# A change to a kernel

A Trainium2 kernel in raw Bass. Each change is traced through the code before it is run; then its result is given, and at the end why.

## The inputs

From the reference program:

~~~python
kernel_name = 'mk_flamingo_gated_d2_seqx_r4_20b055'
~~~

The reference program's inputs, by name, type and shape:

~~~text
x: float32 [8, 256, 512]
ctx_2048: float32 [8, 256, 512]
mask_SxS2_bc0: bool [256, 256]
mask_BxS2_bk0: bool [8, 256]
g_xattn: float32 [2]
g_ffn: float32 [2]
L0_xattn_Wq: float32 [512, 512]
L0_xattn_bq: float32 [512]
L0_xattn_Wk: float32 [128, 512]
L0_xattn_bk: float32 [128]
L0_xattn_Wv: float32 [128, 512]
L0_xattn_bv: float32 [128]
L0_xattn_Wo: float32 [512, 512]
L0_xattn_bo: float32 [512]
L0_ffn_w_fc: float32 [2048, 512]
L0_ffn_w_proj: float32 [512, 2048]
L1_xattn_Wq: float32 [512, 512]
L1_xattn_Wg: float32 [512, 512]
L1_xattn_bg: float32 [512]
L1_xattn_Wkv: float32 [1024, 512]
L1_xattn_Wo: float32 [512, 512]
L1_ffn_w12: float32 [8, 512, 512]
L1_ffn_w3: float32 [8, 512, 256]
L1_ffn_router_w: float32 [8, 512]
L1_ffn_expert_bias: float32 [8]
L1_ffn_sw1: float32 [2048, 512]
L1_ffn_sw2: float32 [2048, 512]
L1_ffn_sw3: float32 [512, 2048]
~~~

## The kernel

This version passes the check below. Parts that the changes do not touch are left out, as marked.

~~~python
from contextlib import ExitStack
import concourse.bass as bass
from concourse import mybir
F32 = mybir.dt.float32
F16 = mybir.dt.float16
U8 = mybir.dt.uint8
I32 = mybir.dt.int32
ALU = mybir.AluOpType
ACT = mybir.ActivationFunctionType
AX_X = mybir.AxisListType.X
P = 128
B, S, D = 8, 256, 512
# ... lines 13 to 15 left out
H0, G0, HD0 = 32, 8, 16
# ... lines 17 to 19 left out
FS, E, FR = 2048, 8, 256
TOP = 2
NT = (B * S * TOP - E) // P + E
CH = 256
# ... lines 24 to 34 left out
def flamingo(nc, a, out, phases="ABCD"):
    with ExitStack() as ctx:
        used = {}
        def sb(name, shape, dt=F32, stack=None):
            used[name] = used.get(name, 0) + 1
            name = name if used[name] == 1 else f"{name}_{used[name]}"
            return (stack or ctx).enter_context(nc.sbuf_tensor(name, shape, dt))
# ... lines 42 to 59 left out
        bank = [ctx.enter_context(nc.psum_tensor(f"bank{i}", [P, 512], F32)) for i in range(8)]
# ... lines 61 to 91 left out
        def three(out_ap, lhi, llo, rhi, rlo, first, last_one):
            nc.tensor.matmul(out_ap, lhi, rhi, start=first, stop=False)
# ... lines 94 to 105 left out
        l_ch, l_var, l_rstd, l_nm, l_half = (sem("l_" + n) for n in ("chain", "var", "rstd", "nmean", "half"))
# ... lines 107 to 127 left out
        def ln_moments(dve, kind, b):
# ... lines 129 to 137 left out
            nc.vector.tensor_scalar(n_ve[:, l % 2, :], n_mv[:, l % 2, :, 1], 1e-5, None, ALU.add).then_inc(l_var, 1)
# ... lines 139 to 142 left out
        def ln_mean(dve, kind, b):
            l = nth[(kind, b)]
            dve.wait_ge(l_rstd, l + 1)
            nc.vector.scalar_tensor_tensor(out=n_mean[:, l % 2, :], in0=n_mv[:, l % 2, :, 0], scalar=-1.0,
                                           in1=n_rstd[:, l % 2, :], op0=ALU.mult, op1=ALU.mult).then_inc(l_nm, 1)
# ... lines 148 to 228 left out
def phase_a(nc, a, env):
    sem, bank, bank16, X, ident, ident16, tg = (env[k] for k in (
        "sem", "bank", "bank16", "X", "ident", "ident16", "tg"))
# ... lines 232 to 235 left out
    def sb(name, shape, dt=F32):
        return env["sb"](name, shape, dt, stack=st)
    KV = G0 * HD0
    NEG, ONE = 3 * HD0, 3 * HD0 + 1
# ... lines 240 to 268 left out
    blow = sb("a_blow", [1, NB], F16)
    ones2 = sb("a_ones2", [2, P], F16)
    bias_of = {"q": slice(0, D), "kv": slice(D, D + 2 * KV), "o": slice(D + 2 * KV, NB)}
    madd = sb("a_madd", [P, 2, S], F16)
    maddT = sb("a_maddT", [P, 2, S], F16)
    pad = sb("a_pad", [P, 2, B, 2])
    qs = sb("a_qs", [P, 2, H0, STK], F16)
    qT = sb("a_qT", [P, 2, H0 // 2, S], F16)
    ks = sb("a_ks", [P, 2, G0, 3, STK], F16)
    kn, kp = ks[:, :, :, 0, :], ks[:, :, :, 1, :]
    kT = sb("a_kT", [P, 2, 2 * G0, S], F16)
    VW = 2 * HD0 + 1
    vv = sb("a_v", [P, 3, 2, G0, VW], F16)
    mx = sb("a_mx", [P, 2, 2, 2, H0 // 4])
    nmx = sb("a_nmx", [P, 2, 2, H0 // 2], F16)
    nT = sb("a_nT", [H0 // 2, 2, 2 * P], F16)
    NP = 4
# ... lines 286 to 298 stand in the diff
    x_in = [sem(f"n_x{i}") for i in range(3)]
    c_in = [sem(f"n_c{i}") for i in range(2)]
    w_in, o_in, g_tr, g_hi, g_lo = (sem("g_" + n) for n in ("in", "wo_in", "tr", "hi", "lo"))
    o_hi, o_lo, o_tp = (sem("o_" + n) for n in ("hi", "lo", "turned"))
    n_ch, n_var, n_rstd, n_nm, n_nrm, n_half = (sem("n_" + n) for n in (
        "chain", "var", "rstd", "nmean", "normed", "half"))
    c_hi, c_lo, c_wr, x_hi, x_lo = (sem("n_" + n) for n in ("chi", "clo", "cwritten", "xhi", "xlo"))
    c_tp = [sem(f"n_cturned{i}") for i in range(2)]
    x_tp = [sem(f"n_xturned{i}") for i in range(2)]
    s_in = [sem(f"t_in{i}") for i in range(NST)]
    t_use, t_mag, t_part, t_tot, t_red, t_ch = (sem("t_" + n) for n in (
        "use", "mag", "part", "tot", "red", "chain"))
    t_tp = [sem(f"t_turned{i}") for i in range(2)]
    NS = 2 * G0 * 2
    LAG = 3
    BST, BAV, BS, BM = 0, 2, 4, 6
    PQ, PK = (10, 14), (12, 16)
# ... lines 316 to 322 stand in the diff
    CUT_AT = [1, 6, 11, 17, 23, 28]
    LAST_AT = [1, 3, 5, 7, 9, 11, 13, 15, 17, 19, 21, 23, 25, 27]
    def which(m):
        u = m % 16
        return u // 8, 4 * (m // 16) + 2 * (u // 4 % 2) + u % 2, u // 2 % 2
    def summed(b, n):
        if b < 4 and n in SUM_AT:
            return 8 * b + SUM_AT.index(n)
    def cut_piece(b, n):
        if 4 <= b < 7 and n in CUT_AT:
            return 6 * (b - 4) + CUT_AT.index(n)
        if b == 7 and n in LAST_AT:
            return 18 + LAST_AT.index(n)
    def xt_count(f):
        return 64 * (f // 2 + f % 2)
    def ct_count(f):
        return 64 * (f // 2 + 1)
# ... lines 340 to 352 left out
    with nc.Block() as block:
        @block.sync
        def _(sp):
# ... lines 356 to 386 left out
            def place_maxima(b, h):
                sp.wait_ge(ev["nc"], 2 * b + h + 1)
                for half in range(2):
                    r = 4 * HD0 * half + NEG
                    sp.dma_start(qT[r:r + 1, b % 2, 8 * h:8 * h + 8, :], nT[8 * half:8 * half + 8, h, :])\
# ... lines 392 to 427 left out
            for b in range(B):
# ... lines 429 to 431 left out
                for n in range(NS):
# ... lines 433 to 452 left out
        def _(pe):
            pe.sem_inc(ev["AV"], 4)
            def wait(n, b, count=1, per=1):
                pe.wait_ge(ev[n], b * per + count)
# ... lines 457 to 464 left out
            def q_of(b, tt):
# ... lines 466 to 472 left out
                if tt == 0 and b >= 3:
                    wait("x0", b - 3)
                project(bank[BM][:, :], XTh, XTl, wqh, wql, b, tt, f"Q{tt}", "q")
            def kv_of(b, tt):
                if tt:
                    wait("lv0", b)
                else:
# ... lines 480 to 482 left out
                    if b >= 3:
                        wait("x1", b - 3)
# ... lines 485 to 508 left out
            def scores(b, par, m):
                tt, g, half = which(m)
                bk = bank[BS + m % 2]
                wait("M", b, m + 1, NS)
# ... lines 513 to 515 left out
                if half == 0:
                    nc.tensor.matmul(bk[:, :].rearrange("p (r k) -> p r k", r=2), ident16[:, :],
                                     madd[:, tt, :].unsqueeze(1).broadcast_to([P, 2, S]), start=True, stop=True)
                for r in range(2):
                    last = nc.tensor.matmul(bk[:, r * S:(r + 1) * S], qT[:, par, 2 * g + r, tt * P:(tt + 1) * P],
                                            kT[:, par, 2 * g + half, :], start=False, stop=True,
                                            skip_group_check=True)
                last.then_inc(ev["S"], 1)
            def turn_maxima(b, h):
                wait("nm", b, h + 1, 2)
                for tt in range(2):
                    last = nc.tensor.transpose(bank16(BM)[0:H0 // 2, tt * P:(tt + 1) * P], nmx[:, h, tt, :], ident16[:, :])
                last.then_inc(ev["nt"], 1)
            def turned_scores(b, par, n):
                g, half, kc = n // 4, n // 2 % 2, n % 2
                bk = bank[BST + n % 2]
                wait("E", b, n + 1, NS)
                if n % 16 == 0:
                    wait(f"ng{n // 16}", b, 32, 32)
                if half == 0:
                    nc.tensor.matmul(bk[:, :].rearrange("p (r k) -> p r k", r=2), ident16[:, :],
                                     maddT[:, kc, :].unsqueeze(1).broadcast_to([P, 2, S]), start=True, stop=True)
                nc.tensor.matmul(bk[:, :], kT[:, par, 2 * g + half, kc * P:(kc + 1) * P],
                                 qT[:, par, 2 * g:2 * g + 2, :].rearrange("p r q -> p (r q)"),
# ... lines 540 to 563 stand in the diff
                                                   ident[:, :])
                    last.then_inc(ev[f"To{tt}"], 1)
            def output(b, tt):
                if b == 0 and tt == 0:
                    pe.wait_ge(o_tp, 16 * 2 * KC)
                wait(f"lO{tt}", b)
                for k in range(KC):
                    env["three"](bank[BM + tt][:, :], oTh[:, tt, k, :], oTl[:, tt, k, :], woh[:, k, :], wol[:, k, :],
                                 k == 0, False)
                nc.tensor.matmul(bank[BM + tt][:, :], ones2[:, :], bias[:, bias_of["o"]], start=False,
                                 stop=True).then_inc(ev[f"O{tt}"], 1)
            for t in range(2):
                pe.wait_ge(n_nrm, t + 1)
                for k in range(KC):
                    last = nc.tensor.transpose(bank[t][:, k * P:(k + 1) * P], stage[:, t, k * P:(k + 1) * P], ident[:, :])
                last.then_inc(g_tr, 1)
            pe.wait_ge(w_in, 48)
# ... lines 581 to 610 left out
            for m in range(NS):
# ... lines 612 to 626 left out
            def body(b, par, more, more2):
# ... lines 628 to 632 left out
                for n in range(NS):
# ... lines 634 to 637 left out
                    if n >= LAG:
                        times_v(b, n - LAG)
                    elif b:
                        times_v(b - 1, NS + n - LAG)
# ... lines 642 to 655 left out
                    if b and n == OTURN:
# ... lines 657 to 659 left out
                        if b >= 2:
                            wait("x1", b - 2)
# ... lines 662 to 664 left out
                    if more and n == NEG0:
                        if more2:
                            wait("lq1", b + 2)
                        elif b:
                            wait("x0", b - 1)
# ... lines 670 to 682 left out
            for n in range(NS - LAG, NS):
# ... lines 684 to 688 left out
        def _(act):
            act.sem_inc(ev["E"], 2)
            def wait(n, b, count=1, per=1):
                act.wait_ge(ev[n], b * per + count)
            def high_q(b, tt):
# ... lines 694 to 696 left out
                nc.scalar.activation(qs[:, tt, :, 0:2 * HD0].rearrange("p h (r c) -> p h r c", r=2),
                                     bank[BM][:, :].rearrange("p (h c) -> p h c", h=H0).unsqueeze(2)
                                     .broadcast_to([P, H0, 2, HD0]), ACT.Copy, scale=HD0 ** -0.5)\
                  .then_inc(ev[f"hq{tt}"], 1)
            def high_kv(b, tt):
                wait(f"KV{tt}", b)
                if b:
                    wait("tk", b - 1, tt + 3, 4)
                k4 = bank[BM + 1][:, 0:KV].rearrange("p (g c) -> p g c", g=G0).unsqueeze(2).broadcast_to([P, G0, 2, HD0])
                p4, n4 = (t[:, tt, :, 0:3 * HD0].rearrange("p g (r c) -> p g r c", r=3)[:, :, 0:3:2, :] for t in (kp, kn))
                nc.scalar.activation(vv[:, b % 3, tt, :, 0:HD0], bank[BM + 1][:, KV:2 * KV].rearrange("p (g c) -> p g c", g=G0),
                                     ACT.Copy).then_inc(ev[f"hv{tt}"], 1)
                if b == 0:
                    act.wait_ge(k_ch, 2)
                nc.scalar.activation(ks[:, tt, :, 0:2, ONE], pad[:, tt, b:b + 1, :].broadcast_to([P, G0, 2]), ACT.Copy)
                nc.scalar.activation(p4, k4, ACT.Copy)
                nc.scalar.activation(n4, k4, ACT.Copy, scale=-1.0).then_inc(ev[f"hk{tt}"], 1)
            def take_maxima(b, h):
                wait("nt", b, h + 1, 2)
# ... lines 716 to 721 stand in the diff
                    nc.scalar.activation(oTh[:, tt], bank[BM + tt][:, :].rearrange("p (k c) -> p k c", k=KC), ACT.Copy)\
                      .then_inc(ev[f"hO{tt}"], 1)
            def normal(f, t):
                act.wait_ge(n_nm, f + 1)
                if f:
                    act.wait_ge(c_lo, 2 * f + 2)
                dst = fbuf[:, t, :] if f else stage[:, t, :]
                nc.scalar.activation(dst, X[:, 2 * f + t, :], ACT.Identity, bias=nmean[:, t:t + 1],
                                     scale=rstd[:, t:t + 1]).then_inc(n_nrm, 1)
            def absolute(i):
                act.wait_ge(s_in[i % NST], 16 * (i // NST) + 16)
                if i >= 2:
                    act.wait_ge(t_use, i - 1)
                nc.scalar.activation(tern[:, i % 2, :], stage[:, i % NST, :], ACT.Abs,
                                     accum_out=part[:, i:i + 1]).then_inc(t_use, 1)
            def sign(i):
                act.wait_ge(t_mag, i + 1)
# ... lines 739 to 745 left out
            nc.scalar.activation(bias[0:1, :], brow[:, :], ACT.Copy).then_inc(k_bhi, 1)
            normal(0, 0)
            normal(0, 1)
            for g in range(8):
# ... lines 750 to 755 left out
                    dst, src = wkvh[:, 2 * (g - 6):2 * (g - 6) + 2, :], bank[g][:, :].rearrange("p (k c) -> p k c", k=2)
                nc.scalar.activation(dst, src, ACT.Copy).then_inc(g_hi, 1)
            for tt in range(2):
                high_q(0, tt)
                high_kv(0, tt)
            normal(1, 0)
            normal(1, 1)
            for tt in range(2):
                high_q(1, tt)
                high_kv(1, tt)
            take_maxima(0, 0)
            normal(2, 0)
            normal(2, 1)
            take_maxima(0, 1)
            def body(b, par, more, more2):
                for n in range(NS):
                    wait("ST", b, n + 1, NS)
                    act.wait_ge(ev["AV"], b * NS + n + 1)
# ... lines 774 to 779 stand in the diff
                        sign(cut_piece(b, n))
                    if b and n == NEG1:
                        take_maxima(b, 1)
                    if b and n == OTURN:
                        high_output(b - 1)
                    if more and n == NEG0:
                        take_maxima(b + 1, 0)
                    if b + 3 < B and n in (11, 13):
                        normal(b + 3, (n - 11) // 2)
                    if not more2:
                        continue
                    for tt in range(2):
                        if n == PQ[tt] + 1:
                            high_q(b + 2, tt)
# ... lines 794 to 799 stand in the diff
            pool.sem_inc(ev["L"], 2)
            nc.gpsimd.memset(mhalf[:, :], -0.5).then_inc(n_half, 1)
            nc.gpsimd.memset(ones[:, :], 1.0).then_inc(n_half, 1)
            nc.gpsimd.memset(unround[:, :], -ROUND).then_inc(n_half, 1)
            pool.wait_ge(n_half, 3)
            def deviation(f):
                pool.wait_ge(n_var, f + 1)
                nc.gpsimd.tensor_tensor(rstd[:, :], ve[:, :], mhalf[:, :], ALU.pow).then_inc(n_rstd, 1)
            def ctx_high(f, t):
                pool.wait_ge(c_in[t], 16 * f + 16)
                if f >= 2:
                    pool.wait_ge(x_tp[(f - 1) % 2], xt_count(f - 1))
                elif f:
                    pool.wait_ge(c_tp[0], ct_count(0))
                    pool.wait_ge(c_wr, 64)
                nc.gpsimd.tensor_copy(fcut[:, t, 0, :], fbuf[:, t, :]).then_inc(c_hi, 1)
            def ctx_low(f, t):
# ... lines 817 to 851 left out
            FRONT = {2: (ctx_high, 0), 4: (ctx_low, 0), 7: (ctx_high, 1), 9: (ctx_low, 1),
                     14: (x_high, 0), 16: (x_low, 0), 19: (x_high, 1), 21: (x_low, 1)}
            def body(b, par, more, more2):
                for n in range(NS):
                    pool.wait_ge(ev["E"], b * NS + n + 3)
                    nc.gpsimd.tensor_tensor(pl[:, n % NP, :], prob[:, n % 2, :], ph[:, n % NP, :],
                                            ALU.subtract).then_inc(ev["L"], 1)
                    if b + 3 < B:
                        if n == 5:
                            deviation(b + 3)
                        if n in FRONT:
                            part_of, t = FRONT[n]
                            part_of(b + 3, t)
            bodies(body)
        @block.vector
        def _(dve):
            for n, credit in (("ON", 2), ("M", 2)):
# ... lines 869 to 875 stand in the diff
                if f < 3:
                    dve.wait_ge(x_in[f], 16)
                if f:
                    dve.wait_ge(n_nrm, 2 * f)
                for t in range(2):
                    last = nc.vector.bn_stats(stats[:, t, :], X[:, 2 * f + t, :])
                nlink(last)
                nc.vector.memset(hold[:, :], 0.0)
                for t in range(2):
                    last = nc.vector.bn_aggr(mv[:, t, :], stats[:, t, :])
                nlink(last)
                nc.vector.tensor_scalar(ve[:, :], mv[:, :, 1], 1e-5, None, ALU.add).then_inc(n_var, 1)
            def mean(f):
                dve.wait_ge(n_rstd, f + 1)
                nc.vector.scalar_tensor_tensor(out=nmean[:, :], in0=mv[:, :, 0], scalar=-1.0, in1=rstd[:, :],
                                               op0=ALU.mult, op1=ALU.mult).then_inc(n_nm, 1)
            def magnitude(i):
# ... lines 893 to 895 left out
                nc.vector.tensor_scalar(stage[:, l % NST, :], stage[:, l % NST, :], scale[:, 2 + m:3 + m], ROUND,
                                        ALU.mult, ALU.add).then_inc(t_mag, 1)
            def scales():
                dve.wait_ge(t_tot, 1)
                tlink(nc.vector.tensor_scalar(scale[:, 0:2], bank[BM + 1][:, 0:2], 1.0 / (F0 * D), None, ALU.mult))
                tlink(nc.vector.tensor_scalar(scale[:, 4:6], scale[:, 0:2], 1e-6, None, ALU.add))
                tlink(nc.vector.reciprocal(scale[:, 2:4], scale[:, 4:6]))
                nc.vector.tensor_tensor(scale[:, 6:7], scale[:, 1:2], tg[:, 2:3], ALU.mult).then_inc(t_red, 1)
            def low_q(b, tt):
                wait(f"hq{tt}", b)
                nc.vector.scalar_tensor_tensor(out=qs[:, tt, :, 2 * HD0:3 * HD0],
                                               in0=bank[BM][:, :].rearrange("p (h c) -> p h c", h=H0), scalar=HD0 ** -0.5,
                                               in1=qs[:, tt, :, 0:HD0], op0=ALU.mult, op1=ALU.subtract)\
                  .then_inc(ev[f"lq{tt}"], 1)
            def low_kv(b, tt):
                wait(f"hk{tt}", b)
                k3 = bank[BM + 1][:, 0:KV].rearrange("p (g c) -> p g c", g=G0)
                nc.vector.tensor_tensor(kn[:, tt, :, HD0:2 * HD0], kp[:, tt, :, 0:HD0], k3, ALU.subtract)
                nc.vector.tensor_tensor(kp[:, tt, :, HD0:2 * HD0], k3, kp[:, tt, :, 0:HD0],
                                        ALU.subtract).then_inc(ev[f"lk{tt}"], 1)
                wait(f"hv{tt}", b)
                nc.vector.tensor_tensor(vv[:, b % 3, tt, :, HD0 + 1:VW],
                                        bank[BM + 1][:, KV:2 * KV].rearrange("p (g c) -> p g c", g=G0),
                                        vv[:, b % 3, tt, :, 0:HD0], ALU.subtract).then_inc(ev[f"lv{tt}"], 1)
            def take(b, tt, h, what):
                dst, src, n, c = (qT, BM, "tq", "cq") if what == "q" else (kT, BM + 1, "tk", "ck")
                wait(n, b, 2 * h + tt + 1, 4)
                nc.vector.tensor_copy(dst[:, b % 2, 8 * h:8 * h + 8, tt * P:(tt + 1) * P],
                                      bank16(src).rearrange("p (j q) -> p j q", j=8)).then_inc(ev[c], 1)
            def maxima(b, m):
                tt, g, half = which(m)
                h = m // 16
                wait("S", b, m + 1, NS)
                nc.vector.tensor_reduce(mx[:, h, tt, half, 2 * (g % 4):2 * (g % 4) + 2],
                                        bank[BS + m % 2][:, :].rearrange("p (r k) -> p r k", r=2), AX_X, ALU.max)\
                  .then_inc(ev["M"], 1)
                if m % 16 == 15:
                    wait("M", b, m + 3, NS)
                    if b:
                        wait("nt", b - 1, h + 1, 2)
# ... lines 936 to 951 stand in the diff
                    wait(f"hO{tt}", b)
                    nc.vector.tensor_tensor(oTl[:, tt], bank[BM + tt][:, :].rearrange("p (k c) -> p k c", k=KC),
                                            oTh[:, tt], ALU.subtract).then_inc(ev[f"lO{tt}"], 1)
            def residual(b):
                for tt in range(2):
                    wait(f"O{tt}", b)
                    nc.vector.scalar_tensor_tensor(out=X[:, 2 * b + tt, :], in0=bank[BM + tt][:, :], scalar=tg[:, 0:1],
                                                   in1=X[:, 2 * b + tt, :], op0=ALU.mult, op1=ALU.add)\
                      .then_inc(ev[f"x{tt}"], 1)
            klink = Chain(dve, k_ch)
            nc.vector.memset(qs[:, :, :, :], 0.0)
            nc.vector.memset(ks[:, :, :, :, :], 0.0)
            klink(nc.vector.memset(mx[:, :, :, :, :], 0.0))
            nc.vector.memset(qs[:, :, :, ONE:ONE + 1], 1.0)
            nc.vector.memset(kp[:, :, :, NEG:NEG + 1], 1.0)
            nc.vector.memset(kn[:, :, :, NEG:NEG + 1], -1.0)
            nc.vector.memset(vv[:, :, :, :, HD0:HD0 + 1], 1.0)
# ... lines 969 to 985 left out
            nc.vector.tensor_scalar(padf[:, :], pad8[:, :], MASKED, None, ALU.mult).then_inc(k_pad, 1)
            nc.vector.tensor_scalar(madd[:, :, :], m8[:, :, :], MASKED, None, ALU.mult).then_inc(k_m, 1)
            dve.wait_ge(k_tr, 1)
            nc.vector.tensor_scalar(pad[:, :, :, 0], bank[0][:, 0:2 * B].rearrange("p (t b) -> p t b", t=2), -1.0, None,
                                    ALU.mult)
# ... lines 991 to 1002 left out
            for m in range(NS):
                if m == 4:
                    moments(2)
                if m == 8:
                    mean(2)
                if m in (4, 12):
                    low_q(1, m // 8)
                if m in (8, 16):
                    low_kv(1, m // 8 - 1)
                if m in (21, 25):
                    take(1, (m - 21) // 4, 0, "q")
                if m in (23, 27):
                    take(1, (m - 23) // 4, 0, "k")
                maxima(0, m)
            def body(b, par, more, more2):
                link = Chain(dve, ev["ch"], b * PER)
                if b == 4:
# ... lines 1020 to 1028 stand in the diff
                        residual(b - 1)
                    if b + 3 < B and n == 4:
                        moments(b + 3)
                    if b + 3 < B and n == 8:
                        mean(b + 3)
                    if cut_piece(b, n) is not None:
                        magnitude(cut_piece(b, n))
                    if more:
                        maxima(b + 1, n)
                        if TURN1 <= n < TURN1 + 4:
                            take(b + 1, (n - TURN1) // 2, 1, "qk"[(n - TURN1) % 2])
                    if not more2:
                        continue
                    for tt in range(2):
                        if n == PQ[tt] + 1:
                            low_q(b + 2, tt)
                        if n == PK[tt] + 1:
                            low_kv(b + 2, tt)
                    if TURN0 <= n < TURN0 + 4:
                        take(b + 2, (n - TURN0) // 2, 0, "qk"[(n - TURN0) % 2])
                old[0] = link
                if b == 3:
                    dve.wait_ge(t_use, NPIECE)
# ... lines 1052 to 1058 stand in the diff
def phase_b(nc, a, env):
    sem, bank, X, ident, tg = (env[k] for k in ("sem", "bank", "X", "ident", "tg"))
    wfc, wpj, scale, fx, fcut, cwh, cwl = (env[k] for k in ("wfc", "wpj", "scale", "fx", "fcut", "cwh", "cwl"))
    xch, xcl, CTh, CTl, c_ct, ctx_hi, ctx_lo = (env[k] for k in ("xch", "xcl", "CTh", "CTl", "c_ct", "ctx_hi", "ctx_lo"))
    st = ExitStack()
    def sb(name, shape, dt=F32):
        return env["sb"](name, shape, dt, stack=st)
    NH = F0 // D
    HC = F0 // P
    LEAD = 4
    XTh = sb("b_xTh", [P, KC, LEAD * P], F16)
    XTl = sb("b_xTl", [P, KC, LEAD * P], F16)
    fstats = sb("b_fstats", [P, LEAD, 6])
    fmv = sb("b_fmv", [P, LEAD, 2])
    fve = sb("b_fve", [P, LEAD, 2])
    frs = sb("b_frs", [P, LEAD, 2, 2])
    fq = sb("b_fq", [P, LEAD, 3])
# ... lines 1076 to 1095 left out
    b_mh, b_ch, f_var, f_rs, f_nm, f_xn, f_cl, f_hi, f_lo = (sem("bf_" + n) for n in (
        "half", "chain", "var", "rstd", "nmean", "normed", "clipped", "hi", "lo"))
# ... lines 1098 to 1104 left out
    with nc.Block() as block:
# ... lines 1106 to 1195 left out
        def _(act):
# ... lines 1197 to 1213 left out
            def high(n):
# ... lines 1215 to 1217 left out
                for g in range(NH):
                    cols = slice(g * D, (g + 1) * D)
                    nc.scalar.activation(hcut[:, n % 2, 0, cols], h32[:, n % 2, cols], ACT.Copy).then_inc(b_hi, 1)
            def high_weight(g):
                w, k = group(g)
                act.wait_ge(w_tr, g + 1)
                nc.scalar.activation(cwh[:, w, k, :], bank[6 + g % 2][:, :], ACT.Copy).then_inc(w_hi, 1)
# ... lines 1225 to 1317 left out
        def _(dve):
            link = Chain(dve, b_ch)
            def front_moments(f, v):
# ... lines 1321 to 1326 left out
                nc.vector.tensor_scalar(fve[:, s, v:v + 1], fmv[:, s, 1:2], (1e-5, 1e-6)[v], None,
                                        ALU.add).then_inc(f_var, 1)
            def front_mean(f, v):
                s = f % LEAD
                dve.wait_ge(f_rs, 2 * f + v + 1) if f >= LEAD else dve.wait_ge(f_rs, LEAD * v + f + 1)
                nc.vector.scalar_tensor_tensor(out=frs[:, s, v, 1:2], in0=fmv[:, s, 0:1], scalar=-1.0,
                                               in1=frs[:, s, v, 0:1], op0=ALU.mult, op1=ALU.mult).then_inc(f_nm, 1)
            def clip(x, q):
                link(nc.vector.tensor_reduce(q[:, 0:1], x, AX_X, ALU.max, apply_absolute_value=True))
                nc.vector.tensor_scalar(q[:, 1:2], q[:, 0:1], WITHIN, None, ALU.mult)
                link(nc.vector.tensor_scalar(q[:, 2:3], q[:, 0:1], -WITHIN, None, ALU.mult))
# ... lines 1338 to 1347 left out
            def moments(n):
                nc.vector.memset(hold[:, :], 0.0)
                link(nc.vector.bn_aggr(mv[:, n % 2, :], stats[:, n % 2, :, :].rearrange("p h s -> p (h s)")))
                nc.vector.tensor_scalar(ve[:, n % 2:n % 2 + 1], mv[:, n % 2, 1:2], 1e-6, None, ALU.add).then_inc(b_var, 1)
            def mean(n):
                dve.wait_ge(b_rs, n + 1)
                nc.vector.scalar_tensor_tensor(out=rs[:, n % 2, 1:2], in0=mv[:, n % 2, 0:1], scalar=-1.0,
                                               in1=rs[:, n % 2, 0:1], op0=ALU.mult, op1=ALU.mult).then_inc(b_nm, 1)
# ... lines 1356 to 1358 left out
            def result(n):
                dve.wait_ge(b_dn, n + 1)
                nc.vector.scalar_tensor_tensor(out=X[:, n, :], in0=bank[ACC + n % 2][:, :], scalar=scale[:, 6:7],
                                               in1=X[:, n, :], op0=ALU.mult, op1=ALU.add).then_inc(b_out, 1)
# ... lines 1363 to 1420 left out
def phase_c(nc, a, env):
    sem, bank, X, ident, tg = (env[k] for k in ("sem", "bank", "X", "ident", "tg"))
# ... lines 1423 to 1426 left out
    def sb(name, shape, dt=F32):
        return env["sb"](name, shape, dt, stack=st)
    WQ, WG, WK, WV, WO = range(5)
    GPH = P // HD1
    VW, AW = P + 1, P + GPH
# ... lines 1432 to 1436 left out
    vv = sb("c_v", [P, 2, KC, VW])
# ... lines 1438 to 1446 left out
    names = ("K0", "K1", "V0", "V1", "Q0", "Q1", "G0", "G1",
             "eK0", "eK1", "eQ0", "eQ1", "tG0", "tG1", "cV0", "cV1", "lG0", "lG1",
             "pK0", "pK1", "pQ0", "pQ1",
             "SUM", "mSUM", "ATT0", "ATT1", "fATT0", "fATT1", "OG0", "OG1", "hO", "lO", "tO0", "tO1", "O0", "O1",
             "X0", "X1", "ch")
    ev = {n: sem("c_" + n) for n in names}
# ... lines 1453 to 1459 left out
    with nc.Block() as block:
        @block.sync
        def _(sp):
            sp.dma_start(bg[:, :], env["row"](a["L1_xattn_bg"])).then_inc(c_in, 16)
            def turn_output(b):
                if b:
                    sp.wait_ge(ev["O1"], b)
# ... lines 1467 to 1507 left out
        def _(pool):
            nc.gpsimd.memset(vv[:, :, :, P:VW], 1.0).then_inc(c_one, 1)
# ... lines 1510 to 1530 left out
        def _(pe):
            pe.wait_ge(c_one, 1)
            def wait(n, b):
                pe.wait_ge(ev[n], b + 1)
# ... lines 1535 to 1550 left out
            for b in range(B):
# ... lines 1552 to 1564 left out
                for c in range(KC):
                    dst = bank[0][:, c * VW:(c + 1) * VW] if c < 3 else bank[1][:, 0:VW]
                    for tt in range(2):
                        last = nc.tensor.matmul(dst, kk[:, tt, c * P:(c + 1) * P], vv[:, tt, c, :], start=(tt == 0),
# ... lines 1569 to 1572 left out
                for half in range(2):
                    if b:
                        wait(f"X{half}", b - 1)
                    for oc in range(2):
                        o = (2 * half + oc) * P
                        for k in range(KC):
                            last = env["three"](bank[4 + half][:, oc * 2 * P:(oc + 1) * 2 * P],
                                                wh[:, WQ, k, o:o + P], wl[:, WQ, k, o:o + P],
                                                XTh[:, k, b % 2, :], XTl[:, k, b % 2, :], k == 0, k == KC - 1)
                    last.then_inc(ev[f"Q{half}"], 1)
# ... lines 1583 to 1595 left out
        def _(act):
            def step(n, b, dst, src, then, func=ACT.Copy, scale=1.0):
# ... lines 1598 to 1600 left out
            def high_output(b):
                for tt in range(2):
# ... lines 1603 to 1605 left out
                    nc.scalar.activation(ogc[:, tt, 0, :], og[:, tt, :], ACT.Copy).then_inc(ev["hO"], 1)
            for b in range(B):
# ... lines 1608 to 1613 left out
                step("V", b, lambda tt: vv[:, tt, :, 0:P], lambda tt: bank[2 + tt][:, :].rearrange("p (k c) -> p k c", k=KC),
# ... lines 1615 to 1625 left out
        def _(dve):
            link = Chain(dve, ev["ch"])
            def wait(n, b):
                dve.wait_ge(ev[n], b + 1)
            def phi(dst, e, src, n):
                link(nc.vector.tensor_scalar(e, e, 1.0, None, ALU.min))
                nc.vector.scalar_tensor_tensor(out=dst, in0=src, scalar=0.0, in1=e, op0=ALU.max,
                                               op1=ALU.add).then_inc(ev[n], 1)
            def result(b):
                for tt in range(2):
                    wait(f"O{tt}", b)
                    xt = X[:, 2 * b + tt, :]
                    nc.vector.scalar_tensor_tensor(out=xt, in0=bank[4 + tt][:, :], scalar=tg[:, 1:2], in1=xt,
                                                   op0=ALU.mult, op1=ALU.add).then_inc(ev[f"X{tt}"], 1)
            def keep_blocks():
                for c0, n, src in ((0, 3, bank[0][:, 0:3 * VW]), (3, 1, bank[1][:, 0:VW])):
                    s3 = src.rearrange("p (c w) -> p c w", c=n)
                    nc.vector.tensor_tensor(kv[:, c0:c0 + n, 0:P], s3[:, :, 0:P],
                                            blocks[:, :].unsqueeze(1).broadcast_to([P, n, P]), ALU.mult)
                    last = nc.vector.tensor_tensor(kv[:, c0:c0 + n, P:AW], s3[:, :, P:VW].broadcast_to([P, n, GPH]),
                                                   heads[:, :].unsqueeze(1).broadcast_to([P, n, GPH]), ALU.mult)
                last.then_inc(ev["mSUM"], 1)
            def attend(b, tt):
# ... lines 1649 to 1653 left out
                nc.vector.tensor_scalar(den[:, tt, 0:3 * GPH].rearrange("p (c h) -> p c h", c=3), a3[:, :, P:AW], 1e-6,
                                        None, ALU.add)
                link(nc.vector.tensor_scalar(den[:, tt, 3 * GPH:H1], a1[:, P:AW], 1e-6, None, ALU.add))
                link(nc.vector.reciprocal(den[:, tt, :], den[:, tt, :]))
                for c in range(3):
                    nc.vector.tensor_tensor(
                        og[:, tt, c * P:(c + 1) * P].rearrange("p (h c) -> p h c", h=GPH),
                        a3[:, c, 0:P].rearrange("p (h c) -> p h c", h=GPH),
                        den[:, tt, c * GPH:(c + 1) * GPH].unsqueeze(2).broadcast_to([P, GPH, HD1]), ALU.mult)
                wait(f"tG{tt}", b)
                nc.vector.tensor_scalar(gt[:, tt, :], gt[:, tt, :], 0.5, 0.5, ALU.mult, ALU.add)
                last = nc.vector.tensor_tensor(
                    og[:, tt, 3 * P:D].rearrange("p (h c) -> p h c", h=GPH),
                    a1[:, 0:P].rearrange("p (h c) -> p h c", h=GPH),
                    den[:, tt, 3 * GPH:H1].unsqueeze(2).broadcast_to([P, GPH, HD1]), ALU.mult)
                last.then_inc(ev[f"fATT{tt}"], 1)
                wait(f"fATT{tt}", b)
                nc.vector.tensor_tensor(og[:, tt, :], og[:, tt, :], gt[:, tt, :], ALU.mult).then_inc(ev[f"OG{tt}"], 1)
            link(nc.vector.reduce_sum(heads[:, :], ident[:, :].rearrange("p (h c) -> p h c", h=GPH), AX_X))
            link(nc.vector.tensor_copy(blocks[:, :].rearrange("p (h c) -> p h c", h=GPH),
                                       heads[:, :].unsqueeze(2).broadcast_to([P, GPH, HD1])))
            dve.wait_ge(c_in, 16)
            for b in range(B):
# ... lines 1677 to 1692 left out
                for tt in range(2):
                    wait(f"G{tt}", b)
                    nc.vector.tensor_tensor(gt[:, tt, :], bank[6 + tt][:, :], bg[:, :], ALU.add).then_inc(ev[f"lG{tt}"], 1)
# ... lines 1696 to 1701 left out
def phase_d(nc, a, env):
    sem, bank, X, ident, tg, three = (env[k] for k in ("sem", "bank", "X", "ident", "tg", "three"))
    XTh, XTl, whs, wls, whd, wld, rows = (env[k] for k in ("XTh", "XTl", "whs", "wls", "whd", "wld", "rows"))
    st = ExitStack()
    def sb(name, shape, dt=F32, stack=None):
        return env["sb"](name, shape, dt, stack=stack or st)
    HC = FR // P
    JC = CH // P
    NS = FS // CH
# ... lines 1711 to 1713 left out
    LAST = NS - 1
# ... lines 1715 to 1752 left out
    before = sb("r_before", [P, TILES, E], F32, rst)
# ... lines 1754 to 1779 left out
    r_in, r_wt, r_whi, r_wlo, r_lg, r_lt, r_turn, r_add, r_sig, r_ch, r_cst, r_one, r_msk, r_cnt, r_cut, r_hot, r_used, \
        r_who, r_done = (sem("r_" + n) for n in (
            "in", "wt", "whi", "wlo", "lg", "ltaken", "turned", "add", "sig", "ch", "const", "ones", "chosen",
# ... lines 1783 to 1808 left out
    for c in range(2, NS):
# ... lines 1810 to 1853 left out
    def act_step(act, s):
# ... lines 1855 to 1861 left out
        nc.scalar.activation(hh[:, s % 2, :], hid[:, s % 2, :], ACT.Copy).then_inc(d_hi, 1)
    def dve_hid(dve, s):
        dve.wait_ge(d_u, s + 1)
        dve.wait_ge(d_s, s + 1)
        nc.vector.tensor_tensor(hid[:, s % 2, :], hid[:, s % 2, :], bank[UP][:, :], ALU.mult).then_inc(d_hm, 1)
# ... lines 1867 to 1869 left out
    def dve_result(dve, n):
        dve.wait_ge(d_dn, (n + 1) * JC)
        for tt in range(TPB):
            xt = X[:, n % BPC * TPB + tt, :]
            last = nc.vector.scalar_tensor_tensor(out=xt, in0=bank[tt][:, :], scalar=tg[:, 3:4], in1=xt,
                                                  op0=ALU.mult, op1=ALU.add)
# ... lines 1876 to 1883 left out
    with nc.Block() as block:
# ... lines 1885 to 1961 left out
        def _(pe):
# ... lines 1963 to 2033 left out
            for s in range(NS * SPC):
# ... lines 2035 to 2065 left out
            pe_down(pe, NS * SPC - 1)
        @block.scalar
        def _(act):
            act.wait_ge(r_wt, 1)
            nc.scalar.activation(rwT[:, :, 0:E], bank[TR][:, 0:KC * E].rearrange("p (k e) -> p k e", k=KC),
                                 ACT.Copy).then_inc(r_whi, 1)
# ... lines 2072 to 2077 left out
            def routed_high(j):
# ... lines 2079 to 2081 left out
                nc.scalar.activation(hh[:, j % 2, 0:FR], bank[ETH + j % 2][:, 0:FR], ACT.Copy).then_inc(e_hi, 1)
            def routed_result(j):
# ... lines 2084 to 2086 left out
                nc.scalar.activation(y[:, j % YR, :], bank[EDN + j % 2][:, :], ACT.Copy).then_inc(e_y, 1)
            for s in range(NS * SPC):
# ... lines 2089 to 2097 left out
                if s < SPC and s % JC == JC - 1:
# ... lines 2099 to 2102 left out
                    nc.scalar.activation(lgT[:, t % 2, :], bank[LG][0:2 * E, :], ACT.Copy).then_inc(r_lt, 1)
# ... lines 2104 to 2107 left out
        def _(dve):
# ... lines 2109 to 2111 left out
            def add_logits():
# ... lines 2113 to 2115 left out
                nc.vector.tensor_tensor(rank[:, :, :], lg[:, :, 0:E], cmp_[:, :, :], ALU.add).then_inc(r_add, 1)
            def take_scores():
                dve.wait_ge(r_sig, 1)
                link(nc.vector.tensor_tensor(sel[:, :, :], sc[:, :, :],
                                             ebias[:, :].unsqueeze(1).broadcast_to([P, TILES, E]), ALU.add))
                link(nc.vector.memset(rank[:, :, :], 0.0))
            def compare(d):
                link(nc.vector.tensor_tensor(cmp_[:, :, 0:E - d], sel[:, :, 0:E - d], sel[:, :, d:E], ALU.is_ge))
                link(nc.vector.tensor_tensor(rank[:, :, d:E], rank[:, :, d:E], cmp_[:, :, 0:E - d], ALU.add))
                link(nc.vector.tensor_tensor(cmp_[:, :, 0:E - d], sel[:, :, d:E], sel[:, :, 0:E - d], ALU.is_gt))
                link(nc.vector.tensor_tensor(rank[:, :, 0:E - d], rank[:, :, 0:E - d], cmp_[:, :, 0:E - d], ALU.add))
            def choose():
                nc.vector.tensor_scalar(chosen[:, :, :], rank[:, :, :], TOP - 0.5, None, ALU.is_lt).then_inc(r_msk, 1)
                link(nc.vector.scalar_tensor_tensor(out=sel[:, :, :], in0=rank[:, :, :], scalar=TOP - 0.5,
                                                    in1=sc[:, :, :], op0=ALU.is_lt, op1=ALU.mult))
                link(nc.vector.reduce_sum(tot[:, :], sel[:, :, :], AX_X))
                link(nc.vector.tensor_scalar(tot[:, :], tot[:, :], 1e-9, None, ALU.add))
                link(nc.vector.reciprocal(inv[:, :], tot[:, :]))
                link(nc.vector.tensor_tensor(sel[:, :, :], sel[:, :, :],
                                             inv[:, :].unsqueeze(2).broadcast_to([P, TILES, E]), ALU.mult))
                link(nc.vector.tensor_scalar(sel[:, :, :], sel[:, :, :], tg[:, 3:4], None, ALU.mult))
                link(nc.vector.memset(before[:, 0, :], 0.0))
            here = bank[TR][:, TILES * E:2 * TILES * E].rearrange("p (t e) -> p t e", t=TILES)
            def prefix(t0, t1):
                dve.wait_ge(r_cnt, 1)
                for t in range(t0, t1):
                    link(nc.vector.tensor_tensor(before[:, t, :], before[:, t - 1, :], here[:, t - 1, :], ALU.add))
            def lay_out():
                link(nc.vector.tensor_tensor(count[:, :], before[:, TILES - 1, :], here[:, TILES - 1, :], ALU.add))
                link(nc.vector.tensor_scalar(count[:, :], count[:, :], 1.0 / P, None, ALU.mult))
                link(nc.vector.tensor_tensor(over[:, :, :], count[:, :].unsqueeze(2).broadcast_to([P, E, TILES]),
                                             stepf[:, 0:TILES].unsqueeze(1).broadcast_to([P, E, TILES]), ALU.is_gt))
                link(nc.vector.reduce_sum(tiles[:, :], over[:, :, :], AX_X))
                link(nc.vector.memset(start[:, 0:1], 0.0))
                for e in range(E):
                    link(nc.vector.tensor_tensor(start[:, e + 1:e + 2], start[:, e:e + 1], tiles[:, e:e + 1], ALU.add))
            def places():
                link(nc.vector.tensor_scalar(count[:, :], start[:, 0:E], float(P), None, ALU.mult))
                link(nc.vector.tensor_tensor(place[:, :, :], before[:, :, :],
                                             bank[TR][:, 0:TILES * E].rearrange("p (t e) -> p t e", t=TILES), ALU.add))
                link(nc.vector.tensor_tensor(place[:, :, :], place[:, :, :],
                                             count[:, :].unsqueeze(1).broadcast_to([P, TILES, E]), ALU.add))
            def slots(c):
                link(nc.vector.tensor_scalar(mask[:, :, :], rank[:, :, :], float(c), None, ALU.is_equal))
                link(nc.vector.tensor_tensor(cmp_[:, :, :], mask[:, :, :], place[:, :, :], ALU.mult))
                link(nc.vector.reduce_sum(slotf[:, c, :], cmp_[:, :, :], AX_X))
                link(nc.vector.tensor_tensor(cmp_[:, :, :], mask[:, :, :], sel[:, :, :], ALU.mult))
                link(nc.vector.reduce_sum(share[:, c, :], cmp_[:, :, :], AX_X))
            def owners():
                link(nc.vector.tensor_copy(slot[:, :, :], slotf[:, :, :]))
                link(nc.vector.tensor_tensor(past[:, :, :], stepf[0:1, 0:NT].unsqueeze(2).broadcast_to([1, NT, E]),
                                             start[0:1, 1:E + 1].unsqueeze(1).broadcast_to([1, NT, E]), ALU.is_ge))
# ... lines 2168 to 2170 left out
            def whereabouts():
                link(nc.vector.tensor_scalar(tile_of[:, :, :], slotf[:, :, :], 1.0 / P, 0.5 / P - 0.5, ALU.mult, ALU.add))
                link(nc.vector.tensor_scalar(tile_of[:, :, :], tile_of[:, :, :], ROUND, None, ALU.add))
                link(nc.vector.tensor_scalar(tile_of[:, :, :], tile_of[:, :, :], ROUND, None, ALU.subtract))
                link(nc.vector.scalar_tensor_tensor(out=row_of[:, :, :], in0=tile_of[:, :, :], scalar=-float(P),
                                                    in1=slotf[:, :, :], op0=ALU.mult, op1=ALU.add))
            def one_hot(n):
# ... lines 2178 to 2181 left out
                nc.vector.tensor_scalar(at_tile[:, n % NO, :], stepf[:, 0:NT], tile_of[:, c, t:t + 1], tokenf[:, t:t + 1],
                                        ALU.is_equal, ALU.mult).then_inc(r_hot, 1)
# ... lines 2184 to 2186 left out
            def combine(n):
# ... lines 2188 to 2191 left out
                nc.vector.scalar_tensor_tensor(out=X[:, t, :], in0=back[:, n % NB, :],
                                               scalar=share[:, n % TOP, t:t + 1],
                                               in1=X[:, t, :], op0=ALU.mult, op1=ALU.add).then_inc(c_x, 1)
            def finish(n):
                dve.wait_ge(d_dn, (n + 1) * JC)
                dve.wait_ge(c_x, TOP * TPB * (n % BPC + 1))
                for tt in range(TPB):
                    xt = X[:, n % BPC * TPB + tt, :]
                    nc.vector.scalar_tensor_tensor(out=xt, in0=bank[tt][:, :], scalar=tg[:, 3:4], in1=xt,
                                                   op0=ALU.mult, op1=ALU.add).then_inc(c_done, 1)
                dve.sem_inc(d_acc, 1)
            def routed_mul(j):
                dve.wait_ge(e_s, j + 1)
                nc.vector.tensor_tensor(hid[:, j % 2, 0:FR], hid[:, j % 2, 0:FR], bank[EUP + j % 2][:, FR:2 * FR],
                                        ALU.mult).then_inc(e_m, 1)
# ... lines 2207 to 2220 left out
            for s in range(NS * SPC):
# ... lines 2222 to 2268 left out
            finish(NS * BPC - 1)
# ... lines 2270 to 2290 left out
~~~

## The check

Each version is built for the chip and then run in the instruction-level simulator with its race detector on. The run must end, and the outputs must be finite and agree with the reference within bounds. A version can fail by a data race, a semaphore race, a deadlock, NaN or inf, wrong values, a read of memory that it has not written, or a refusal by the build. The simulator fills memory that was never written with NaN and refuses most reads of bytes that still belong to an earlier tile.

## Change 1, to the kernel above

~~~diff
--- before.py
+++ after.py
@@ -286,13 +286,15 @@
     prob = sb("a_prob", [P, 2, D])
     ph = sb("a_ph", [P, NP, D], F16)
     pl = sb("a_pl", [P, NP, D], F16)
-    rec = sb("a_rec", [P, 2, 2, 8])
+    rec = sb("a_rec", [P, 2, 2, 4])
+    oa = sb("a_oa", [P, 2, 2, 4, HD0])
+    ob = sb("a_ob", [P, 2, 2, 4, HD0])
     on = sb("a_on", [P, 2, 2, D])
     oTh = sb("a_oTh", [P, 2, KC, P], F16)
     oTl = sb("a_oTl", [P, 2, KC, P], F16)
     names = ("Q0", "Q1", "KV0", "KV1", "hq0", "hq1", "lq0", "lq1", "hk0", "hk1",
              "lk0", "lk1", "hv0", "hv1", "lv0", "lv1", "tq", "tk", "cq", "ck", "S", "M", "nm",
-             "nt", "nc", "ng0", "ng1", "ST", "E", "L", "AV", "ON", "To0", "To1", "hO0", "hO1", "lO0", "lO1", "O0", "O1", "x0", "x1", "ch")
+             "nt", "nc", "ng0", "ng1", "ST", "E", "L", "AV", "ON", "oc", "To0", "To1", "hO0", "hO1", "lO0", "lO1", "O0", "O1", "x0", "x1", "ch")
     ev = {n: sem("a_" + n) for n in names}
     k_in, k_ch, k_pad, k_tr, k_m = (sem("k_" + n) for n in ("in", "chain", "pad", "tr", "mask"))
     k_bin, k_bhi, k_blo, k_bias = (sem("k_" + n) for n in ("bias_in", "bias_hi", "bias_lo", "bias"))
@@ -316,7 +318,7 @@
     TURN0, TURN1 = 19, 0
     NEG0, NEG1 = 18, 4
     OTURN, OUT = 5, (7, 8)
-    NORM = LAG + 8
+    NORM = LAG + 4
     NPIECE = 32
     ROUND = 12582912.0
     SUM_AT = [1, 5, 9, 13, 17, 21, 25, 29]
@@ -540,24 +542,22 @@
                                  start=False, stop=True, skip_group_check=True).then_inc(ev["ST"], 1)
             def times_v(b, n):
                 g, half, kc = n // 4, n // 2 % 2, n % 2
-                if n % 8 == 0:
-                    wait("ON", b, g // 2 + 1, G0 // 2)
+                if n % 4 == 0:
+                    wait("ON", b, g + 1, G0)
                 wait("L", b, n + 3, NS)
-                into = bank[BAV + g // 2 % 2]
+                into = bank[BAV + g % 2]
                 for r in range(2):
                     for qt in range(2):
-                        c = (((qt * 2 + g % 2) * 2 + r) * 2 + half) * (HD0 + 1)
+                        c = ((qt * 2 + r) * 2 + half) * VW
                         q = slice((2 * r + qt) * P, (2 * r + qt + 1) * P)
-                        first = n % 8 == 0 and r == 0 and qt == 0
-                        nc.tensor.matmul(into[:, c:c + HD0 + 1], ph[:, n % NP, q], vv[:, b % 3, kc, g, 0:HD0 + 1],
+                        first = n % 4 == 0 and r == 0 and qt == 0
+                        nc.tensor.matmul(into[:, c:c + VW], ph[:, n % NP, q], vv[:, b % 3, kc, g, :],
                                          start=first, stop=False, skip_group_check=True)
-                        nc.tensor.matmul(into[:, c:c + HD0], ph[:, n % NP, q], vv[:, b % 3, kc, g, HD0 + 1:VW],
-                                         start=False, stop=False, skip_group_check=True)
                         last = nc.tensor.matmul(into[:, c:c + HD0 + 1], pl[:, n % NP, q], vv[:, b % 3, kc, g, 0:HD0 + 1],
                                                 start=False, stop=(kc == 1), skip_group_check=True)
                 last.then_inc(ev["AV"], 1)
             def turn_output(b):
-                wait("ON", b, G0 // 2 + 2, G0 // 2)
+                wait("ON", b, G0 + 2, G0)
                 for tt in range(2):
                     for k in range(KC):
                         last = nc.tensor.transpose(bank[BM + tt][:, k * P:(k + 1) * P], on[:, b % 2, tt, k * P:(k + 1) * P],
@@ -716,6 +716,13 @@
                 if b:
                     act.wait_ge(ev[f"ng{h}"], 32 * b)
                 nc.scalar.activation(nT[:, h, :], bank16(BM)[0:H0 // 2, 0:2 * P], ACT.Copy).then_inc(ev["nc"], 1)
+            def low_values(b, g):
+                wait("AV", b, 4 * g + 4 + NP, NS)
+                if G0 * b + g >= 2:
+                    act.wait_ge(ev["ON"], G0 * b + g + 1)
+                nc.scalar.activation(oa[:, g % 2], bank[BAV + g % 2][:, 0:8 * VW]
+                                     .rearrange("p (t h c) -> p t h c", t=2, h=4)[:, :, :, HD0 + 1:VW], ACT.Copy)\
+                  .then_inc(ev["oc"], 1)
             def high_output(b):
                 for tt in range(2):
                     wait(f"To{tt}", b)
@@ -774,6 +781,9 @@
                     wait("L", b, n + 1, NS)
                     nc.scalar.activation(ph[:, n % NP, :], bank[BST + n % 2][:, :], ACT.Exp)
                     nc.scalar.activation(prob[:, n % 2, :], bank[BST + n % 2][:, :], ACT.Exp).then_inc(ev["E"], 1)
+                    if n % 4 == NORM % 4 and (b or n >= NORM):
+                        g = G0 * b + (n - NORM) // 4
+                        low_values(g // G0, g % G0)
                     if summed(b, n) is not None:
                         absolute(summed(b, n))
                     if cut_piece(b, n) is not None:
@@ -794,6 +804,7 @@
                         if n == PK[tt] + 1:
                             high_kv(b + 2, tt)
             bodies(body)
+            low_values(B - 1, G0 - 1)
             high_output(B - 1)
         @block.gpsimd
         def _(pool):
@@ -869,7 +880,7 @@
                 dve.sem_inc(ev[n], credit)
             def wait(n, b, count=1, per=1):
                 dve.wait_ge(ev[n], b * per + count)
-            PER = G0 // 2
+            PER = G0
             nlink = Chain(dve, n_ch)
             tlink = Chain(dve, t_ch)
             def moments(f):
@@ -936,16 +947,17 @@
                     nc.vector.tensor_scalar(nmx[:, h, :, :].rearrange("p t e -> p (t e)"),
                                             mx[:, h].rearrange("p t e j -> p (t e j)"), -1.0, None, ALU.mult)\
                       .then_inc(ev["nm"], 1)
-            def normalise(link, b, p):
-                wait("AV", b, 8 * p + 8 + NP, NS)
-                wait("ON", b, p + 1, G0 // 2)
-                o = bank[BAV + p % 2][:, 0:16 * (HD0 + 1)].rearrange("p (t h c) -> p t h c", t=2, h=8)
-                link(nc.vector.reciprocal(rec[:, p % 2], o[:, :, :, HD0]))
-                if b >= 2 and p == 0:
+            def normalise(link, b, g):
+                wait("oc", b, g + 1, G0)
+                wait("ON", b, g + 1, G0)
+                o = bank[BAV + g % 2][:, 0:8 * VW].rearrange("p (t h c) -> p t h c", t=2, h=4)
+                nc.vector.reciprocal(rec[:, g % 2], o[:, :, :, HD0])
+                link(nc.vector.tensor_tensor(ob[:, g % 2], o[:, :, :, 0:HD0], oa[:, g % 2], ALU.add))
+                if b >= 2 and g == 0:
                     wait("To1", b - 2)
-                nc.vector.tensor_tensor(on[:, b % 2, :, p * P:(p + 1) * P].rearrange("p t (h c) -> p t h c", h=8),
-                                        o[:, :, :, 0:HD0],
-                                        rec[:, p % 2].unsqueeze(3).broadcast_to([P, 2, 8, HD0]), ALU.mult)\
+                nc.vector.tensor_tensor(on[:, b % 2, :, 4 * HD0 * g:4 * HD0 * (g + 1)]
+                                        .rearrange("p t (h c) -> p t h c", h=4), ob[:, g % 2],
+                                        rec[:, g % 2].unsqueeze(3).broadcast_to([P, 2, 4, HD0]), ALU.mult)\
                   .then_inc(ev["ON"], 1)
             def low_output(b):
                 for tt in range(2):
@@ -1020,9 +1032,9 @@
                     scales()
                 for n in range(NS):
                     if b and n == 3:
-                        normalise(old[0], b - 1, G0 // 2 - 1)
-                    if n >= NORM and (n - NORM) % 8 == 0:
-                        normalise(link, b, (n - NORM) // 8)
+                        normalise(old[0], b - 1, G0 - 1)
+                    if n >= NORM and (n - NORM) % 4 == 0:
+                        normalise(link, b, (n - NORM) // 4)
                     if b and n == OTURN + 1:
                         low_output(b - 1)
                     if b and n == OUT[1] + 1:
@@ -1052,7 +1064,7 @@
                     nc.vector.reduce_sum(sums[:, :], part[:, :].rearrange("p (m u) -> p m u", m=2), AX_X).then_inc(t_part, 1)
             old = [None]
             bodies(body)
-            normalise(old[0], B - 1, G0 // 2 - 1)
+            normalise(old[0], B - 1, G0 - 1)
             low_output(B - 1)
             residual(B - 1)
     st.close()
~~~

### Trace

1. The diff, hunk by hunk.
 - Buffers: `rec` shrinks to [P,2,2,4]; `oa` and `ob` [P,2,2,4,16] fp32 are added; semaphore `oc` is added.
 - `NORM` goes from 11 to 7.
 - `times_v`: four-n groups, bank `BAV + g % 2`, a 33-column ph matmul in place of a 17-column one plus a 16-column one; `turn_output` waits on `G0 + 2`.
 - Act: `low_values` copies columns 17:33 of each group to `oa` and increments `oc`; it is called in the body and once after it.
 - `PER` becomes 8.
 - `normalise` works per g, adds `oa` to the PSUM values into `ob`, then multiplies by `rec`.
 - The DVE call sites move to a period of 4, with a last call for g = 7.

2. Columns. `VW` is 33 and `c = ((qt * 2 + r) * 2 + half) * VW`. The last slot is 7*33 = 231, ending at 264, within 512. The readers view `0:8 * VW` as t=2, h=4, c=33, so t = qt and h = 2r + half. The output column is 64g + 16h, hence head 4g + 2r + half. The old form gave 8p + 4(g%2) + 2r + half, which is the same head.

3. Values. `vv[..., g, :]` holds the high part at 0:16, ones at 16 (`memset(vv[:, :, :, :, HD0:HD0 + 1], 1.0)`) and the low part at 17:33 (`low_kv`). The product gives ph·vhigh, the row sum and ph·vlow; the pl matmul adds to columns 0:17. `ob` = columns 0:16 + `oa` restores all three terms. The old code read the same bytes of `vv`, so no new byte lacks a writer.

4. Do the written-bits stay right? `first` holds at n%4 == 0, r = qt = 0, and clears the whole bank. At n=0 the slots with half=0 overwrite, and at n=1 (kc=1) they accumulate. At n=2 half=1 finds clear bits and overwrites. The pl matmul follows its ph matmul in issue order, and matmuls complete in program order by the Trainium skill's TensorE page. Columns 17:33 never receive a `stop=True`; the PSUM page says that flag has no effect on data or bits, and `skip_group_check=True` is set. Values hold; the builder's view of an unstopped column is a small open point.

5. Bank reuse. Write G = 8b + g. `ON` starts with credit 2. `wait("ON", b, g + 1, G0)` asks for G+1, so G-1 normalises are done, which includes G-2, the last user of the same bank. At G=0 and 1 the credit is enough; at G=2 it asks for 3, one real normalise; at G=63 it asks for 64, 62 done. 8 is even, so g%2 matches G%2 across batches.

6. Could Act read the bank beside PE or DVE? `low_values` waits on AV ≥ 32b+4g+8. AV starts at 4, so 32b+4g+4 products are done, n = 4g+3 included. DVE waits for `oc` ≥ G+1 before its first PSUM read, so it comes after Act's read and, through Act, after PE's writes. PE rewrites the bank for G+2 only after normalise G, which itself follows `oc`. All three pairs are ordered, with no bank collision.

7. Reuse of `oa`, `ob`, `rec`. Act writes `oa[g % 2]` for G≥2 after ON ≥ G+1, so the reading add of G-2 is over. DVE waits for the same ON before writing `rec` and `ob`. Within a normalise, `reciprocal` is unlinked but the add behind it is linked. The VectorE queue is strict FIFO, and the chain's wait on the add stands between both writes and the multiply. The same form stands in `clip`, where only the last of two writes is linked. That closes.

8. Chain count. One link per normalise, eight per batch. Batch b starts at 8b; links for g=0..6 bring it to 8b+7, and `normalise(old[0], b - 1, G0 - 1)` at n=3 of the next batch brings it to 8b+8 before the new link's first use at n=7. `PER = G0` agrees.

9. Call counts. Act acts at n%4 == 3. For b=0, n=3 is skipped; n=7,11,...,31 give g=0..6. For b=1, n=3: 8 + (-4)//4 = 7, so `low_values(0, 7)`. The final call gives (7,7), AV ≥ 224+28+8 = 260 = 4+256, reached after PE's last `times_v`. Total 64 `oc` increments. DVE makes 7 calls per batch plus one at n=3 or after the end: 64 as well.

10. Deadlock? DVE trip n now waits for Act trip n, where it once waited for PE.
 - Act trip 7 needs ST of PE trip 7 and AV of `times_v(b,3)`, PE trip 6. PE's scores of trip 7 need M of maxima 5, DVE trip 5. `output(b-1,0)` around trip 7 needs `lO0` from DVE trip 6.
 - At trip 11 Act runs `low_values` ahead of `sign`, while DVE runs `normalise` ahead of `magnitude`; `sign` needs `t_mag` of trip 11, but `oc` is already given. At trip 3 of b=7 the order is the same.
 - `high_q` at 11 also comes after `low_values`.
 - PE trip 11 asks `times_v(b,8)` for normalise(b,0), DVE trip 7. PE trip 31 asks for g=5, DVE trip 27.
 - `high_output` at Act trip 5 needs `To`, from turn_output after ON 8(b-1)+10, i.e. normalise(b-1,7) at DVE trip 3 and Act trip 3. These come earlier. No cycle appears in the printed lines; lines 581 to 688 are partly left out, but every edge seen has slack.

11. Operands. The Act copy reads PSUM as [2,4,16] and writes fp32 SBUF. The add takes one PSUM input and one SBUF input, within the rule of one PSUM tensor input. The multiply keeps the earlier rank of three free dims, with both inputs starting at partition 0. `on` is guarded by `To1` at g=0 for b≥2, as its slot needs. The vv slot has the same reader span as before.

12. Resources. SBUF grows by 2048 - 64 = 1984 bytes per partition; the total cannot be formed. One more semaphore; that total is not printed in full either.

13. Weighing: the riskiest new access is Act's read of `bank[BAV + g % 2]` beside DVE and PE; it is closed by `wait("oc", b, g + 1, G0)` followed by PE's wait on `ON`. What remains is unseen space, the semaphore count and the unstopped low columns. The forecast is that the version passes.

Verdict before the run: it passes the check (chance of passing: 88 in 100).

### Result

The version passed the check. It also gave the right result on a Trainium2 chip.

## Why change 1 passed

A near version deadlocked:

~~~text
DeadlockException: Deadlock detected!
simulate(): machine quiescent with 48 timeline(s) still parked — deadlock:
  core 0 I-1670: parked on SemWait { wait: SyncWait { sync_type: semaphore, id: 148, ant_name: Some("a_ON"), wait_mode: sem_ge_imm, wait_value: Some(10), wait_reg: None }, receive_overhead_ns: 29 }
  core 0 I-1690: parked on DeviceAcqu
~~~

From that version to this one:

~~~diff
--- before.py
+++ after.py
@@ -319,5 +319,5 @@
     NEG0, NEG1 = 18, 4
     OTURN, OUT = 5, (7, 8)
-    NORM = LAG + 5
+    NORM = LAG + 4
     NPIECE = 32
     ROUND = 12582912.0
@@ -782,6 +782,6 @@
                     nc.scalar.activation(ph[:, n % NP, :], bank[BST + n % 2][:, :], ACT.Exp)
                     nc.scalar.activation(prob[:, n % 2, :], bank[BST + n % 2][:, :], ACT.Exp).then_inc(ev["E"], 1)
-                    if n % 4 == (NORM - 1) % 4 and (b or n >= NORM - 1):
-                        g = G0 * b + (n + 1 - NORM) // 4
+                    if n % 4 == NORM % 4 and (b or n >= NORM):
+                        g = G0 * b + (n - NORM) // 4
                         low_values(g // G0, g % G0)
                     if summed(b, n) is not None:
~~~

The fragile point is the number of `normalise` calls per batch. The loop calls it where `n >= NORM and (n - NORM) % 4 == 0`, with n up to 31. With `NORM = LAG + 4`, that is n = 7, 11, ..., 31: seven calls, g = 0 to 6. `normalise(old[0], b - 1, G0 - 1)` supplies g = 7 at trip 3 of the next batch, so `ON` rises by eight per batch.

The near version has `NORM = LAG + 5`, so n = 8, 12, ..., 28: six calls. The call for g = 6 would fall at n = 32, outside the loop. Its Act calls still fall at 7, 11, ..., 31, so only DVE loses a group. From the credit of 2, `ON` reaches 8, and the call for g = 7 brings it to 9. `wait("ON", b, G0 + 2, G0)` in `turn_output(0)` asks for 10 at PE trip 5. The next increment could come only from DVE trip 8, which the stalled pipeline likely never reaches. The message shows a wait on `a_ON` for 10. It names no engine, so `turn_output(0)` is the likely waiter.

The deciding rule comes from the code: increments before a wait, credit included, must reach its value.

The trace in hindsight. The forecast was right. Step 9 decided it: seven calls in the loop plus one later, 64 in all, which is exactly what the near version lacks; step 10 then placed normalise(b-1,7) ahead of the `turn_output` wait. Step 13 named the bank sharing as the riskiest access; that is ordered as step 6 says, though the near version broke on the call count. Step 10 rested partly on left-out PE lines, and step 7 on the unprinted `Chain`. The pass settles the doubts of steps 4 and 12 for this build: the low columns without `stop=True`, the space and the semaphore count. The chip run gave right values too.

To carry over. When a change regroups work inside a fixed loop and shifts its starting trip, list the trips at which each engine's call fires, the carried-over call included, and compare the total with the credit and value of every wait on that semaphore.
